# A change to a kernel

A Trainium2 kernel in Tile for eight cores. Each change is traced through the code before it is run; then its result is given, and at the end why.

## The inputs

From the reference program:

~~~python
kernel_name = 'mk_adaln_d1_jaxref_r8_658952'
_drawn_inputs = setup_float32
def setup_float32(seed: int=0):
    np.random.seed(seed)
    _w = jnp.asarray
    def _L0_attn_setup():
        import jax, jax.numpy as jnp
        import numpy as np
        D = 128
        key = jax.random.key(0)
        k0, k1, k2, k3 = jax.random.split(key, 4)
        x = jax.random.normal(k0, (4, 256, D), dtype=jnp.float32)
        Wk = jax.random.normal(k1, (D, D), dtype=jnp.float32) * 0.02
        Wq = jax.random.normal(k2, (D, D), dtype=jnp.float32) * 0.02
        Wv = jax.random.normal(k3, (D, D), dtype=jnp.float32) * 0.02
        return {'x': x, 'Wk': Wk, 'Wq': Wq, 'Wv': Wv}
    _L0_attn_in = _L0_attn_setup()
    def _L0_ffn_setup():
        import jax, jax.numpy as jnp
        import numpy as np
        B, S, H, E, K = (2, 128, 128, 8, 2)
        F = 4 * H
        key = jax.random.key(0)
        ks = jax.random.split(key, 8)
        std = 0.02
        return {'x': jax.random.normal(ks[0], (B, S, H), jnp.float32), 'gate_w': jax.random.normal(ks[1], (E, H), jnp.float32) * (std / np.sqrt(H)), 'gate_bias': jnp.zeros((E,), jnp.float32), 'Wu': jax.random.normal(ks[2], (E, F, H), jnp.float32) * std, 'bu': jnp.zeros((E, F), jnp.float32), 'Wd': jax.random.normal(ks[3], (E, H, F), jnp.float32) * std, 'bd': jnp.zeros((E, H), jnp.float32), 'sWu': jax.random.normal(ks[4], (F, H), jnp.float32) * std, 'sbu': jnp.zeros((F,), jnp.float32), 'sWd': jax.random.normal(ks[5], (H, F), jnp.float32) * std, 'sbd': jnp.zeros((H,), jnp.float32)}
    _L0_ffn_in = _L0_ffn_setup()
    _L0_c = _w((lambda *s: np.random.randn(*s).astype(np.float32) * 0.05)(2, 128))
    _L0_wmod = _w((lambda *s: np.random.randn(*s).astype(np.float32) * 0.05)(128, 6 * 128) * 128 ** (-0.5))
    _d = {'L0_attn_x': _L0_attn_in['x'], 'L0_attn_Wk': _L0_attn_in['Wk'], 'L0_attn_Wq': _L0_attn_in['Wq'], 'L0_attn_Wv': _L0_attn_in['Wv'], 'L0_ffn_gate_w': _L0_ffn_in['gate_w'], 'L0_ffn_gate_bias': _L0_ffn_in['gate_bias'], 'L0_ffn_Wu': _L0_ffn_in['Wu'], 'L0_ffn_bu': _L0_ffn_in['bu'], 'L0_ffn_Wd': _L0_ffn_in['Wd'], 'L0_ffn_bd': _L0_ffn_in['bd'], 'L0_ffn_sWu': _L0_ffn_in['sWu'], 'L0_ffn_sbu': _L0_ffn_in['sbu'], 'L0_ffn_sWd': _L0_ffn_in['sWd'], 'L0_ffn_sbd': _L0_ffn_in['sbd'], 'L0_c': _L0_c, 'L0_wmod': _L0_wmod}
    _x0 = _d['L0_attn_x']
    _d['L0_attn_x'] = jax.random.normal(jax.random.fold_in(jax.random.key(0), 1), (2, 2048, 128), dtype=_x0.dtype)
    del _x0
    return _d
def setup_float32(seed=0):
    import zlib
    import numpy as np
    out = dict(_drawn_inputs(seed))
    spreads = {'L0_ffn_gate_bias': (0.0, 0.352),
     'L0_ffn_bu': (0.0, 0.8),
     'L0_ffn_bd': (0.0, 0.467),
     'L0_ffn_sbu': (0.0, 0.8),
     'L0_ffn_sbd': (0.0, 2.0)}
    factors = {'L0_attn_Wk': 8.0,
     'L0_attn_Wq': 8.0,
     'L0_attn_Wv': 8.0,
     'L0_ffn_gate_w': 5.202,
     'L0_ffn_Wu': 6.016,
     'L0_ffn_Wd': 5.437,
     'L0_ffn_sWu': 8.0,
     'L0_ffn_sWd': 8.0,
     'L0_c': 2.695,
     'L0_wmod': 2.765}
    for name, (base, spread) in spreads.items():
        noise = np.random.default_rng([zlib.crc32(name.encode()), seed]).standard_normal(out[name].shape)
        drawn = base * np.exp(spread * noise) if base else spread * noise
        out[name] = jnp.asarray(drawn.astype(out[name].dtype))
    for name, factor in factors.items():
        out[name] = (out[name] * factor).astype(out[name].dtype)
    return out
def setup_inputs():
    return {k: jnp.asarray(v).astype(jnp.bfloat16) for k, v in setup_float32(0).items()}
~~~

## The kernel

This version passes the check below.

~~~python
import numpy as np
import ml_dtypes
import concourse.bass as bass
from concourse import mybir
from contextlib import ExitStack
BF = mybir.dt.bfloat16
F32 = mybir.dt.float32
I32 = mybir.dt.int32
ALU = mybir.AluOpType
ACTF = mybir.ActivationFunctionType
AX = mybir.AxisListType
NEG = -1e30
def input_shard_spec():
    eight = ("core_a", "core_b", "hbm")
    return {
        "L0_attn_x": ("core_a", None, None),
        "L0_c": ("core_a", None),
        "L0_ffn_Wu": (eight, None, None),
        "L0_ffn_Wd": (eight, None, None),
    }
def _mask_table():
    def tok(i):
        return 256 * (i // 2) + 2 * np.arange(128) + (i % 2)
    t = np.zeros((4, 2, 128, 4, 128), np.float32)
    for j in range(4):
        q = tok(j)
        for i in range(4):
            bad = tok(i)[:, None] > q[None, :]
            t[j, 0, :, i, :] = np.where(bad, NEG, 0.0)
            t[j, 1, :, i, :] = np.where(bad.T, NEG, 0.0)
    return t.reshape(4, 2, 128, 512).astype(ml_dtypes.bfloat16)
def kernel(tc, ins, outs):
    nc = tc.nc
    x = ins["L0_attn_x"][0]
    out = outs[0]
    G8 = [list(range(8))]
    masks = nc.inline_tensor(_mask_table(), name="mask_table")
    with ExitStack() as es:
        cp = es.enter_context(tc.tile_pool(name="cp", bufs=1))
        wp = es.enter_context(tc.tile_pool(name="wp", bufs=3))
        psA = es.enter_context(tc.psum_pool(name="psA", bufs=3))
        psB = es.enter_context(tc.psum_pool(name="psB", bufs=3))
        psO = es.enter_context(tc.psum_pool(name="psO", bufs=2))
        ET = mybir.EngineType
        ALL = {ET.PE, ET.Activation, ET.DVE, ET.Pool, ET.SP}
        manual = ExitStack()
        manual.enter_context(tc.manual_schedule(engines=ALL))
        ident = cp.tile([128, 128], BF, name="ident")
        nc.gpsimd.memset(ident[:], 0.0)
        nc.gpsimd.affine_select(
            out=ident[:], in_=ident[:], compare_op=ALU.not_equal, fill=1.0, base=0,
            pattern=[[-1, 128]], channel_multiplier=1,
        )
        epsT = cp.tile([128, 1], F32, name="epsT")
        nc.gpsimd.memset(epsT[:], 1e-5)
        identP = cp.tile([128, 128], BF, name="identP")
        nc.gpsimd.tensor_scalar(identP[:], ident[:], -1.0 / 128.0, None, ALU.add)
        cT = cp.tile([128, 1], BF, name="cT")
        xg = [cp.tile([128, 4, 128], BF, name=f"xg{g}") for g in range(4)]
        wmod = cp.tile([128, 768], BF, name="wmod")
        wqkv = cp.tile([128, 3, 128], BF, name="wqkv")
        def load_x(eng, g):
            eng.dma_start(
                out=xg[g][:].rearrange("p (b u) d -> p b u d", u=2),
                in_=x[512 * g : 512 * (g + 1), :].rearrange("(b p u) d -> p b u d", p=128, u=2),
            )
        nc.scalar.preload_act_table_set("natural_log_exp_and_others")
        nc.scalar.dma_start(out=cT[:], in_=ins["L0_c"].rearrange("o d -> d o"))
        nc.scalar.dma_start(out=wmod[:], in_=ins["L0_wmod"][:, :])
        nc.scalar.dma_start(out=wqkv[:, 0], in_=ins["L0_attn_Wq"][:, :])
        nc.sync.dma_start(out=wqkv[:, 1], in_=ins["L0_attn_Wk"][:, :])
        pid = nc.sync.partition_id()
        jp = pid % 4
        xqb = cp.tile([128, 4, 128], BF, name="xqb")
        nc.sync.dma_start(
            out=xqb[:],
            in_=x[:, :].rearrange("(s b p u) d -> b u p s d", s=4, b=2, u=2)[bass.ds(jp // 2, 1), bass.ds(jp % 2, 1)].rearrange(
                "b u p s d -> (b u p) s d"
            ),
        )
        load_x(nc.sync, 0)
        load_x(nc.sync, 1)
        mk = cp.tile([128, 512], BF, name="mk")
        nc.sync.dma_start(out=mk[:], in_=masks[bass.ds(jp, 1), 0, :, :].rearrange("o p f -> (o p) f"))
        load_x(nc.sync, 2)
        wun = cp.tile([128, 4, 128], BF, name="wun")
        nc.sync.dma_start(out=wun[:], in_=ins["L0_ffn_Wu"][0].rearrange("(n p) d -> p n d", p=128))
        wdn = cp.tile([128, 512], BF, name="wdn")
        nc.sync.dma_start(out=wdn[:], in_=ins["L0_ffn_Wd"][0])
        load_x(nc.sync, 3)
        swun = cp.tile([128, 4, 128], BF, name="swun")
        nc.sync.dma_start(out=swun[:], in_=ins["L0_ffn_sWu"][:, :].rearrange("(n p) d -> p n d", p=128))
        swdn = cp.tile([128, 512], BF, name="swdn")
        nc.sync.dma_start(out=swdn[:], in_=ins["L0_ffn_sWd"][:, :])
        nc.gpsimd.dma_start(out=wqkv[:, 2], in_=ins["L0_attn_Wv"][:, :])
        misc = cp.tile([44, 128], BF, name="misc")
        nc.gpsimd.dma_start(out=misc[0:32, :], in_=ins["L0_ffn_bu"][:, :].rearrange("e (n p) -> (e n) p", p=128))
        nc.gpsimd.dma_start(out=misc[32:36, :], in_=ins["L0_ffn_sbu"][:].rearrange("(n p) -> n p", p=128))
        nc.gpsimd.dma_start(out=misc[36:44, :], in_=ins["L0_ffn_gate_w"][:, :])
        bd9 = cp.tile([9, 128], BF, name="bd9")
        nc.gpsimd.dma_start(out=bd9[0:8, :], in_=ins["L0_ffn_bd"][:, :])
        nc.gpsimd.dma_start(out=bd9[8:9, :], in_=ins["L0_ffn_sbd"][:].unsqueeze(0))
        gbias = cp.tile([128, 8], BF, name="gbias")
        nc.gpsimd.dma_start(out=gbias[:], in_=ins["L0_ffn_gate_bias"][:].unsqueeze(0).to_broadcast([128, 8]))
        ident32 = cp.tile([128, 128], F32, name="ident32")
        nc.gpsimd.tensor_copy(ident32[:], ident[:])
        wt = cp.tile([128, 4, 9], F32, name="wt")
        nc.gpsimd.memset(wt[:, :, 8:9], 0.1)
        def stats(src, pairs, name):
            t = cp.tile([128, pairs, 6], F32, name=f"st_{name}")
            for b in range(pairs):
                nc.vector.bn_stats(t[:, b], src(b).rearrange("p u d -> p d u"))
            return t
        def rstd(t, pairs, name):
            r = cp.tile([128, pairs, 2], F32, name=f"rs_{name}")
            nc.scalar.activation(r[:], t[:, :, 2::3], ACTF.Ln, scale=1.0 / 128.0, bias=epsT[:])
            nc.scalar.activation(r[:], r[:], ACTF.Exp, scale=-0.5)
            return r
        def normalise(eng, dst, src, st, rs, i):
            b, u = divmod(i, 2)
            eng.tensor_scalar(dst, src, st[:, b, 1 + 3 * u : 2 + 3 * u], rs[:, b, u : u + 1], ALU.subtract, ALU.mult)
        def scale4(dst, src, r):
            nc.vector.tensor_tensor(dst[:], src[:], r[:].rearrange("p b u -> p (b u)").unsqueeze(2).to_broadcast([128, 4, 128]), ALU.mult)
        wz = cp.tile([128, 512], BF, name="wz")
        nc.vector.memset(wz[:], 0.0)
        ones = cp.tile([128, 1], BF, name="ones")
        nc.vector.memset(ones[:], 1.0)
        pwarm = psA.tile([128, 512], F32, name="pwarm", tag="a")
        def warm(n, w=128):
            for _ in range(n):
                nc.tensor.matmul(pwarm[:, 0:w], lhsT=wz[:, 0:128], rhs=wz[:, 0:w], start=True, stop=True)
        xT = [cp.tile([128, 512], BF, name=f"xT{g}") for g in range(4)]
        z = [cp.tile([128, 4, 128], BF, name=f"z{g}") for g in range(4)]
        st = [None] * 4
        rs = [None] * 4
        def kstats(g):
            st[g] = stats(lambda b: xg[g][:, 2 * b : 2 * b + 2, :], 2, f"k{g}")
        def tr4(src):
            pz = psB.tile([128, 512], BF, name="pz", tag="b")
            for i in range(4):
                nc.tensor.transpose(pz[:, i * 128 : (i + 1) * 128], src[:, i], ident[:])
            return pz
        def trw(up, dn):
            pt = psB.tile([128, 1024], BF, name="pt", tag="b")
            for n in range(4):
                nc.tensor.transpose(pt[:, n * 128 : (n + 1) * 128], up[:, n, :], ident[:])
            for n in range(4):
                nc.tensor.transpose(pt[:, 512 + n * 128 : 512 + (n + 1) * 128], dn[:, n * 128 : (n + 1) * 128], ident[:])
            return pt
        ee = cp.tile([128, 3], F32, name="ee")
        warm(6, 512)
        nc.scalar.activation(ee[:, 0:1], cT[:], ACTF.Exp, scale=-1.0)
        nc.vector.tensor_scalar(ee[:, 1:2], ee[:, 0:1], 1.0, None, ALU.add)
        nc.vector.reciprocal(ee[:, 2:3], ee[:, 1:2])
        sc = cp.tile([128, 1], BF, name="sc")
        nc.vector.tensor_tensor(sc[:], ee[:, 2:3], cT[:], ALU.mult)
        pc = psB.tile([128, 8], F32, name="pc", tag="b")
        for n, idx in enumerate((1, 0, 3, 4)):
            nc.tensor.matmul(pc[:, n : n + 1], lhsT=wmod[:, idx * 128 : (idx + 1) * 128], rhs=sc[:], start=True, stop=True)
        warm(4)
        mods = cp.tile([128, 4], F32, name="mods")
        nc.vector.tensor_scalar(mods[:, 0:4:3], pc[:, 0:4:3], 1.0, None, ALU.add)
        nc.vector.tensor_copy(mods[:, 1:3], pc[:, 1:3])
        TP = cp.tile([128, 128], BF, name="TP")
        nc.vector.tensor_scalar(TP[:], identP[:], mods[:, 0:1], None, ALU.mult)
        sab = cp.tile([128, 128], BF, name="sab")
        nc.gpsimd.tensor_copy(sab[:], mods[:, 1:2].to_broadcast([128, 128]))
        scb = cp.tile([128, 128], BF, name="scb")
        nc.gpsimd.tensor_copy(scb[:], sc[:].to_broadcast([128, 128]))
        pw = psB.tile([128, 512], F32, name="pw", tag="b")
        nc.tensor.matmul(pw[:, 0:128], lhsT=wqkv[:, 0], rhs=TP[:], start=True, stop=True)
        nc.tensor.matmul(pw[:, 128:256], lhsT=wqkv[:, 1], rhs=TP[:], start=True, stop=True)
        nc.tensor.matmul(pw[:, 256:257], lhsT=wqkv[:, 0], rhs=sab[:, 0:1], start=True, stop=True)
        AA = cp.tile([128, 257], BF, name="AA")
        warm(3)
        stq = stats(lambda b: xqb[:, 2 * b : 2 * b + 2, :], 2, "q")
        rsq = rstd(stq, 2, "q")
        nc.scalar.copy(AA[:], pw[:, 0:257])
        pM = psB.tile([128, 132], F32, name="pM", tag="b")
        nc.tensor.matmul(pM[:, 0:128], lhsT=AA[:, 0:128], rhs=AA[:, 128:256], start=True, stop=True)
        nc.tensor.matmul(pM[:, 128:129], lhsT=AA[:, 128:256], rhs=AA[:, 256:257], start=True, stop=True)
        M = cp.tile([128, 128], BF, name="M")
        m0 = cp.tile([128, 1], F32, name="m0")
        pzx0 = tr4(xg[0])
        warm(3)
        zq = cp.tile([128, 4, 128], BF, name="zq")
        for i in range(4):
            r = rsq[:, i // 2, i % 2 : i % 2 + 1]
            if i == 3:
                nc.scalar.mul(zq[:, i], xqb[:, i], r)
            else:
                nc.vector.tensor_scalar(zq[:, i], xqb[:, i], r, None, ALU.mult)
        nc.scalar.mul(M[:], pM[:, 0:128], 1.0 / np.sqrt(128.0))
        nc.scalar.mul(m0[:], pM[:, 128:129], 1.0 / np.sqrt(128.0))
        pzq = tr4(zq)
        warm(3)
        kstats(0)
        zqT = cp.tile([128, 512], BF, name="zqT")
        nc.vector.tensor_copy(zqT[:], pzq[:])
        nc.scalar.copy(xT[0][:], pzx0[:])
        rs[0] = rstd(st[0], 2, "k0")
        pG = psB.tile([128, 512], F32, name="pG", tag="b")
        nc.tensor.matmul(pG[:], lhsT=M[:], rhs=zqT[:], start=True, stop=True)
        G = cp.tile([128, 512], BF, name="G")
        nc.scalar.activation(G[:], pG[:], ACTF.Identity, bias=m0[:])
        pz1 = tr4(xg[1])
        pwv = psB.tile([128, 512], F32, name="pwv", tag="b")
        nc.tensor.matmul(pwv[:, 0:128], lhsT=TP[:], rhs=wqkv[:, 2], start=True, stop=True)
        nc.tensor.matmul(pwv[:, 128:256], lhsT=sab[:], rhs=wqkv[:, 2], start=True, stop=True)
        nc.tensor.matmul(pwv[:, 256:384], lhsT=scb[:], rhs=wmod[:, 256:384], start=True, stop=True)
        nc.tensor.matmul(pwv[:, 384:512], lhsT=scb[:], rhs=wmod[:, 640:768], start=True, stop=True)
        scale4(z[0], xg[0], rs[0])
        wvs = cp.tile([128, 512], F32, name="wvs")
        nc.vector.tensor_copy(wvs[:], pwv[:])
        gab = cp.tile([128, 256], F32, name="gab")
        gsg = cp.tile([128, 256], F32, name="gsg")
        def residual_gate(k):
            c = slice(128 * k, 128 * k + 128)
            w = wvs[:, 256 + 128 * k : 384 + 128 * k]
            nc.gpsimd.tensor_scalar(gsg[:, c], w, 0.0, 2.0, ALU.is_ge, ALU.mult)
            nc.gpsimd.tensor_scalar(gsg[:, c], gsg[:, c], -1.0, None, ALU.add)
            nc.gpsimd.tensor_tensor(gab[:, c], w, gsg[:, c], ALU.mult)
            nc.gpsimd.tensor_scalar(gab[:, c], gab[:, c], 0.25, None, ALU.max)
            nc.gpsimd.tensor_tensor(gab[:, c], gab[:, c], gsg[:, c], ALU.mult)
        WV = cp.tile([128, 128], BF, name="WV")
        cst = cp.tile([128, 128], F32, name="cst")
        xqc = cp.tile([128, 4, 128], F32, name="xqc")
        residual_gate(0)
        nc.gpsimd.tensor_tensor(WV[:], wvs[:, 0:128], gab[:, 0:128], ALU.mult)
        nc.gpsimd.tensor_tensor(cst[:], wvs[:, 128:256], gab[:, 0:128], ALU.mult)
        for s in range(4):
            nc.gpsimd.tensor_tensor(xqc[:, s], xqb[:, s], cst[:], ALU.add)
        poA = psO.tile([128, 258], F32, name="poA", tag="o")
        poB = psO.tile([128, 258], F32, name="poB", tag="o")
        def scores(ps, g, i, W):
            blk = slice(i * 128, (i + 1) * 128)
            nc.tensor.matmul(ps[:, 0:128], lhsT=ident[:], rhs=mk[:, blk], start=True, stop=False)
            nc.tensor.matmul(ps[:, 0:128], lhsT=xT[g][:, blk], rhs=G[:, g * 128 : (g + 1) * 128], start=False, stop=True)
            if W > 128:
                nc.tensor.matmul(ps[:, 128:W], lhsT=xT[g][:, blk], rhs=G[:, (g + 1) * 128 : 512], start=True, stop=True)
        def pv(g, i, pT):
            first, last = (g == 0 and i == 0), i == 3
            zi = z[g][:, i]
            for s in range(g, 4):
                po, c = (poA if s < 2 else poB), s % 2
                p = pT[:, (s - g) * 128 : (s - g + 1) * 128]
                nc.tensor.matmul(po[:, c * 128 : (c + 1) * 128], lhsT=zi, rhs=p, start=first and c == 0, stop=False)
                nc.tensor.matmul(po[:, 256 + c : 257 + c], lhsT=p, rhs=ones[:], start=False, stop=(s == g and last and c == 1))
        h2T = cp.tile([128, 512], BF, name="h2T")
        h2T32 = cp.tile([128, 512], F32, name="h2T32")
        x2 = cp.tile([128, 4, 128], F32, name="x2")
        lg = cp.tile([128, 4, 8], F32, name="lg")
        rl = cp.tile([128, 4], F32, name="rl")
        def after(po, h):
            sl = slice(2 * h, 2 * h + 2)
            oz = cp.tile([128, 2, 128], BF, name=f"oz{h}")
            (nc.vector.tensor_copy if h == 0 else nc.scalar.copy)(oz[:].rearrange("p s q -> p (s q)"), po[:, 0:256])
            nc.vector.reciprocal(rl[:, sl], po[:, 256:258])
            pa = psB.tile([128, 2, 128], F32, name="pa", tag="b")
            for k in range(2):
                nc.tensor.matmul(pa[:, k], lhsT=oz[:, k], rhs=WV[:], start=True, stop=True)
            yield
            for k in range(2):
                nc.vector.scalar_tensor_tensor(x2[:, 2 * h + k], pa[:, k], rl[:, 2 * h + k : 2 * h + k + 1], xqc[:, 2 * h + k], ALU.mult, ALU.add)
            st2 = stats(lambda b: x2[:, sl, :], 1, f"x2{h}")
            yield
            rs2 = rstd(st2, 1, f"x2{h}")
            if h == 1:
                dum = cp.tile([128, 2], F32, name="dum")
                nc.scalar.activation(dum[:], rs2[:, 0], ACTF.Tanh)
            yield
            z2 = cp.tile([128, 2, 128], F32, name=f"zz{h}")
            pz2 = psB.tile([128, 256], F32, name="pz2", tag="b")
            for k in range(2):
                normalise(nc.vector, z2[:, k], x2[:, 2 * h + k], st2, rs2, k)
                nc.tensor.transpose(pz2[:, k * 128 : (k + 1) * 128], z2[:, k], ident32[:])
            cols = slice(256 * h, 256 * (h + 1))
            if h == 1:
                nc.scalar.activation(h2T[:, cols], pz2[:], ACTF.Identity, scale=mods[:, 3:4], bias=mods[:, 2:3])
            nc.vector.tensor_scalar(h2T32[:, cols], pz2[:], mods[:, 3:4], mods[:, 2:3], ALU.mult, ALU.add)
            if h == 0:
                nc.vector.tensor_copy(h2T[:, cols], h2T32[:, cols])
            pl = psB.tile([128, 2, 8], F32, name="pl", tag="b")
            for k in range(2):
                nc.tensor.matmul(pl[:, k], lhsT=h2T32[:, cols][:, k * 128 : (k + 1) * 128], rhs=mT[:, 36:44], start=True, stop=True)
            nc.vector.tensor_tensor(lg[:, sl], pl[:], gbias[:].unsqueeze(1).to_broadcast([128, 2, 8]), ALU.add)
            yield
        mine = cp.tile([128, 1024], BF, name="mine")
        every = cp.tile([128, 8, 1024], BF, name="every")
        shw = cp.tile([128, 1024], BF, name="shw")
        mT = cp.tile([128, 44], F32, name="mT")
        units = [(0, [i]) for i in range(4)] + [(1, [i]) for i in range(4)] + [(2, [0, 1]), (2, [2, 3]), (3, [0, 1, 2, 3])]
        pss = {}
        pts = {}
        def unit_scores(n):
            g, blocks = units[n]
            W = 128 * (4 - g)
            ps = psA.tile([128, 512], F32, name="ps", tag="a")
            for k, i in enumerate(blocks):
                scores(ps[:, k * W : (k + 1) * W], g, i, W)
            pss[n] = ps
        def unit_exp(n):
            g, blocks = units[n]
            W = 128 * (4 - g) * len(blocks)
            pT = cp.tile([128, 512], BF, name=f"pT{n}")
            i = blocks[0]
            if g < 2:
                nc.scalar.activation(pT[:, 0:W], pss[n][:, 0:W], ACTF.Exp, scale=rs[g][:, i // 2, i % 2 : i % 2 + 1])
            else:
                nc.scalar.activation(pT[:, 0:W], pss[n][:, 0:W], ACTF.Exp)
            pts[n] = pT
        def unit_pv(n):
            g, blocks = units[n]
            W = 128 * (4 - g)
            for k, i in enumerate(blocks):
                pv(g, i, pts[n][:, k * W : (k + 1) * W])
        unit_scores(0)
        unit_exp(0)
        kstats(1)
        nc.vector.tensor_copy(xT[1][:], pz1[:])
        unit_scores(1)
        unit_exp(1)
        rs[1] = rstd(st[1], 2, "k1")
        unit_scores(2)
        unit_exp(2)
        unit_pv(0)
        scale4(z[1], xg[1], rs[1])
        unit_scores(3)
        unit_exp(3)
        ptm = trw(wun, wdn)
        nc.vector.tensor_copy(mine[:], ptm[:])
        unit_pv(1)
        with tc.collective(replica_groups=G8, shared_outs=[every[:]], sems=1) as cc:
            (recv,) = cc.sems
            inc = cc.remote_dma_broadcast_einops(every[:], mine[:], remote_sem=recv, repeat="R p f -> S p R f")
            cc.wait_inc(recv, inc, acquire=[every[:]])
        unit_scores(4)
        unit_exp(4)
        kstats(2)
        rs[2] = rstd(st[2], 2, "k2")
        unit_pv(2)
        scale4(z[2], xg[2], rs[2])
        unit_scores(5)
        unit_exp(5)
        pz2_ = tr4(z[2])
        nc.vector.tensor_copy(xT[2][:], pz2_[:])
        unit_pv(3)
        unit_scores(6)
        unit_exp(6)
        kstats(3)
        rs[3] = rstd(st[3], 2, "k3")
        unit_pv(4)
        scale4(z[3], xg[3], rs[3])
        unit_scores(7)
        unit_exp(7)
        pz3 = tr4(z[3])
        nc.vector.tensor_copy(xT[3][:], pz3[:])
        unit_pv(5)
        unit_scores(8)
        unit_exp(8)
        unit_pv(6)
        unit_scores(9)
        unit_exp(9)
        unit_pv(7)
        A = after(poA, 0)
        B = after(poB, 1)
        next(A)
        unit_scores(10)
        unit_exp(10)
        pm = psB.tile([128, 48], BF, name="pm", tag="b")
        nc.tensor.transpose(pm[:, 0:44], misc[0:44, :], ident[0:44, 0:44])
        nc.vector.tensor_copy(mT[:], pm[:, 0:44])
        next(A)
        unit_pv(8)
        next(A)
        unit_pv(9)
        unit_pv(10)
        next(B)
        next(A)
        next(B)
        pts_ = trw(swun, swdn)
        next(B)
        nc.vector.tensor_copy(shw[:], pts_[:])
        next(B)
        residual_gate(1)
        manual.close()
        sel = cp.tile([128, 4, 8], F32, name="sel")
        m8 = cp.tile([128, 4, 8], F32, name="m8")
        for s in range(4):
            nc.vector.max(m8[:, s], lg[:, s])
        nc.vector.tensor_tensor(sel[:], lg[:], m8[:, :, 1:2].to_broadcast([128, 4, 8]), ALU.is_ge)
        th = cp.tile([128, 4, 8], F32, name="th")
        nc.scalar.activation(th[:], lg[:], ACTF.Tanh, scale=0.5)
        nc.vector.tensor_scalar(th[:], th[:], 0.5, 0.5, ALU.mult, ALU.add)
        nc.vector.tensor_tensor(th[:], th[:], sel[:], ALU.mult)
        sm = cp.tile([128, 4], F32, name="sm")
        nc.vector.tensor_reduce(sm[:], th[:], AX.X, ALU.add)
        nc.vector.tensor_scalar(sm[:], sm[:], 1e-6, None, ALU.add)
        nc.vector.reciprocal(sm[:], sm[:])
        nc.vector.tensor_tensor(wt[:, :, 0:8], th[:], sm[:].unsqueeze(2).to_broadcast([128, 4, 8]), ALU.mult)
        wb = cp.tile([128, 4, 9], BF, name="wb")
        nc.vector.tensor_copy(wb[:], wt[:])
        acc = cp.tile([128, 4, 128], F32, name="acc")
        def up(W, bias, c0, n, a1):
            for k in range(4):
                pu = psA.tile([128, 512], F32, name="pu", tag="a")
                nc.tensor.matmul(pu[:, 0:n], lhsT=W[:, k * 128 : (k + 1) * 128], rhs=h2T[:, c0 : c0 + n], start=True, stop=True)
                nc.scalar.activation(a1[:, k, 0:n], pu[:, 0:n], ACTF.Gelu, bias=bias[:, k : k + 1])
        def down(W, a1, py, slots):
            for s in range(slots):
                for n in range(4):
                    nc.tensor.matmul(
                        py[:, s], lhsT=a1[:, n, s * 128 : (s + 1) * 128], rhs=W[:, 512 + n * 128 : 512 + (n + 1) * 128],
                        start=(n == 0), stop=(n == 3),
                    )
        for e in [8] + list(range(7)):
            W = shw[:] if e == 8 else every[:, e, :]
            a1 = wp.tile([128, 4, 512], BF, name="a1", tag="a1")
            up(W, mT[:, 4 * e : 4 * e + 4], 0, 512, a1)
            if e == 8:
                pwt = psB.tile([9, 512], BF, name="pwt", tag="b")
                for s in range(4):
                    nc.tensor.transpose(pwt[:, s * 128 : (s + 1) * 128], wb[:, s], ident[:])
                wT = cp.tile([9, 512], BF, name="wT")
                nc.vector.tensor_copy(wT[:], pwt[:])
                pbd = psB.tile([128, 4, 128], F32, name="pbd", tag="b")
                for s in range(4):
                    nc.tensor.matmul(pbd[:, s], lhsT=wT[:, s * 128 : (s + 1) * 128], rhs=bd9[:], start=True, stop=True)
                nc.vector.tensor_copy(acc[:], pbd[:])
            py = psO.tile([128, 4, 128], F32, name="py", tag="o")
            down(W, a1, py, 4)
            for s in range(4):
                nc.vector.scalar_tensor_tensor(acc[:, s], py[:, s], wt[:, s, e : e + 1], acc[:, s], ALU.mult, ALU.add)
        W = every[:, 7, :]
        W1 = cp.tile([128, 1024], BF, name="W1")
        nc.vector.tensor_copy(W1[:, 0:512], W[:, 0:512])
        nc.vector.tensor_tensor(
            W1[:, 512:1024].rearrange("p (n h) -> p n h", h=128), W[:, 512:1024].rearrange("p (n h) -> p n h", h=128),
            gab[:, 128:256].unsqueeze(1).to_broadcast([128, 4, 128]), ALU.mult,
        )
        nc.vector.tensor_tensor(acc[:], acc[:], gab[:, 128:256].unsqueeze(1).to_broadcast([128, 4, 128]), ALU.mult)
        nc.vector.tensor_tensor(acc[:], acc[:], x2[:], ALU.add)
        res = [cp.tile([128, 2, 128], BF, name=f"res{h}") for h in range(2)]
        full = [cp.tile([128, 2, 8, 128], BF, name=f"full{h}") for h in range(2)]
        for h in range(2):
            a1 = wp.tile([128, 4, 256], BF, name="a1", tag="a1")
            up(W1, mT[:, 28:32], 256 * h, 256, a1)
            py = psO.tile([128, 2, 128], F32, name="py", tag="o")
            down(W1, a1, py, 2)
            for k in range(2):
                s = 2 * h + k
                nc.vector.scalar_tensor_tensor(res[h][:, k], py[:, k], wt[:, s, 7:8], acc[:, s], ALU.mult, ALU.add)
        with tc.collective(replica_groups=G8, shared_outs=[full[0][:], full[1][:]], sems=2) as cc:
            incs = [
                cc.remote_dma_broadcast_einops(full[h][:], res[h][:], remote_sem=cc.sems[h], repeat="R p s d -> S p s R d")
                for h in range(2)
            ]
            for h in range(2):
                cc.wait_inc(cc.sems[h], incs[h], acquire=[full[h][:]])
        for h in range(2):
            for b in range(2):
                for k in range(2):
                    s = 2 * h + k
                    eng = nc.sync if k == 0 else nc.scalar
                    eng.dma_start(
                        out=out[b, 512 * s : 512 * (s + 1), :].rearrange("(k p u) d -> p k u d", p=128, u=2),
                        in_=full[h][:, k, b * 4 : (b + 1) * 4, :].rearrange("p (k u) d -> p k u d", u=2),
                    )
~~~

## The check

Each version is built for the chip and then run in the instruction-level simulator with its race detector on. The run must end, and the outputs must be finite and agree with the reference within bounds. A version can fail by a data race, a semaphore race, a deadlock, NaN or inf, wrong values, a read of memory that it has not written, or a refusal by the build. The simulator fills memory that was never written with NaN and refuses most reads of bytes that still belong to an earlier tile. Tile gives a tile its slot at its first write; tiles of one tag take their slots in the order in which the code first writes them, while other ready work may be reordered; a deadlock over slots is found when the kernel is built.

## Change 1, to the kernel above

~~~diff
--- before.py
+++ after.py
@@ -119,18 +119,16 @@
         def normalise(eng, dst, src, st, rs, i):
             b, u = divmod(i, 2)
             eng.tensor_scalar(dst, src, st[:, b, 1 + 3 * u : 2 + 3 * u], rs[:, b, u : u + 1], ALU.subtract, ALU.mult)
-        def scale4(dst, src, r):
-            nc.vector.tensor_tensor(dst[:], src[:], r[:].rearrange("p b u -> p (b u)").unsqueeze(2).to_broadcast([128, 4, 128]), ALU.mult)
         wz = cp.tile([128, 512], BF, name="wz")
         nc.vector.memset(wz[:], 0.0)
-        ones = cp.tile([128, 1], BF, name="ones")
-        nc.vector.memset(ones[:], 1.0)
         pwarm = psA.tile([128, 512], F32, name="pwarm", tag="a")
         def warm(n, w=128):
             for _ in range(n):
                 nc.tensor.matmul(pwarm[:, 0:w], lhsT=wz[:, 0:128], rhs=wz[:, 0:w], start=True, stop=True)
         xT = [cp.tile([128, 512], BF, name=f"xT{g}") for g in range(4)]
-        z = [cp.tile([128, 4, 128], BF, name=f"z{g}") for g in range(4)]
+        V = [cp.tile([128, 4, 129], BF, name=f"V{g}") for g in range(4)]
+        for g in range(4):
+            nc.vector.memset(V[g][:, :, 128:129], 1.0)
         st = [None] * 4
         rs = [None] * 4
         def kstats(g):
@@ -154,35 +152,43 @@
         nc.vector.reciprocal(ee[:, 2:3], ee[:, 1:2])
         sc = cp.tile([128, 1], BF, name="sc")
         nc.vector.tensor_tensor(sc[:], ee[:, 2:3], cT[:], ALU.mult)
+        sc2 = cp.tile([128, 128], BF, name="sc2")
+        nc.vector.tensor_scalar(sc2[:], sc[:].to_broadcast([128, 128]), 2.0, None, ALU.mult)
         pc = psB.tile([128, 8], F32, name="pc", tag="b")
         for n, idx in enumerate((1, 0, 3, 4)):
             nc.tensor.matmul(pc[:, n : n + 1], lhsT=wmod[:, idx * 128 : (idx + 1) * 128], rhs=sc[:], start=True, stop=True)
-        warm(4)
         mods = cp.tile([128, 4], F32, name="mods")
         nc.vector.tensor_scalar(mods[:, 0:4:3], pc[:, 0:4:3], 1.0, None, ALU.add)
         nc.vector.tensor_copy(mods[:, 1:3], pc[:, 1:3])
+        pg = psB.tile([128, 256], F32, name="pg", tag="b")
+        nc.tensor.matmul(pg[:, 0:128], lhsT=sc2[:], rhs=wmod[:, 256:384], start=True, stop=True)
+        nc.tensor.matmul(pg[:, 128:256], lhsT=sc2[:], rhs=wmod[:, 640:768], start=True, stop=True)
         TP = cp.tile([128, 128], BF, name="TP")
         nc.vector.tensor_scalar(TP[:], identP[:], mods[:, 0:1], None, ALU.mult)
         sab = cp.tile([128, 128], BF, name="sab")
         nc.gpsimd.tensor_copy(sab[:], mods[:, 1:2].to_broadcast([128, 128]))
-        scb = cp.tile([128, 128], BF, name="scb")
-        nc.gpsimd.tensor_copy(scb[:], sc[:].to_broadcast([128, 128]))
+        stq = stats(lambda b: xqb[:, 2 * b : 2 * b + 2, :], 2, "q")
+        rsq = rstd(stq, 2, "q")
         pw = psB.tile([128, 512], F32, name="pw", tag="b")
         nc.tensor.matmul(pw[:, 0:128], lhsT=wqkv[:, 0], rhs=TP[:], start=True, stop=True)
         nc.tensor.matmul(pw[:, 128:256], lhsT=wqkv[:, 1], rhs=TP[:], start=True, stop=True)
         nc.tensor.matmul(pw[:, 256:257], lhsT=wqkv[:, 0], rhs=sab[:, 0:1], start=True, stop=True)
         AA = cp.tile([128, 257], BF, name="AA")
-        warm(3)
-        stq = stats(lambda b: xqb[:, 2 * b : 2 * b + 2, :], 2, "q")
-        rsq = rstd(stq, 2, "q")
         nc.scalar.copy(AA[:], pw[:, 0:257])
+        gab = cp.tile([128, 256], F32, name="gab")
+        gsg = cp.tile([128, 256], F32, name="gsg")
+        ga2 = cp.tile([128, 256], F32, name="ga2")
+        pgs = cp.tile([128, 256], F32, name="pgs")
+        nc.vector.tensor_copy(pgs[:], pg[:])
+        nc.vector.scalar_tensor_tensor(ga2[:, 0:128], pgs[:, 0:128], -1.0, pgs[:, 0:128], ALU.mult, ALU.max)
+        nc.vector.tensor_scalar(gsg[:, 0:128], pgs[:, 0:128], 0.0, 0.5, ALU.is_ge, ALU.subtract)
+        nc.vector.scalar_tensor_tensor(gab[:, 0:128], ga2[:, 0:128], 0.5, gsg[:, 0:128], ALU.max, ALU.mult)
         pM = psB.tile([128, 132], F32, name="pM", tag="b")
         nc.tensor.matmul(pM[:, 0:128], lhsT=AA[:, 0:128], rhs=AA[:, 128:256], start=True, stop=True)
         nc.tensor.matmul(pM[:, 128:129], lhsT=AA[:, 128:256], rhs=AA[:, 256:257], start=True, stop=True)
         M = cp.tile([128, 128], BF, name="M")
         m0 = cp.tile([128, 1], F32, name="m0")
         pzx0 = tr4(xg[0])
-        warm(3)
         zq = cp.tile([128, 4, 128], BF, name="zq")
         for i in range(4):
             r = rsq[:, i // 2, i % 2 : i % 2 + 1]
@@ -192,46 +198,43 @@
                 nc.vector.tensor_scalar(zq[:, i], xqb[:, i], r, None, ALU.mult)
         nc.scalar.mul(M[:], pM[:, 0:128], 1.0 / np.sqrt(128.0))
         nc.scalar.mul(m0[:], pM[:, 128:129], 1.0 / np.sqrt(128.0))
+        pwv = psB.tile([128, 256], F32, name="pwv", tag="b")
+        nc.tensor.matmul(pwv[:, 0:128], lhsT=TP[:], rhs=wqkv[:, 2], start=True, stop=True)
+        nc.tensor.matmul(pwv[:, 128:256], lhsT=sab[:], rhs=wqkv[:, 2], start=True, stop=True)
         pzq = tr4(zq)
-        warm(3)
         kstats(0)
         zqT = cp.tile([128, 512], BF, name="zqT")
         nc.vector.tensor_copy(zqT[:], pzq[:])
         nc.scalar.copy(xT[0][:], pzx0[:])
         rs[0] = rstd(st[0], 2, "k0")
+        WV = cp.tile([128, 128], BF, name="WV")
+        nc.vector.tensor_tensor(WV[:], pwv[:, 0:128], gab[:, 0:128], ALU.mult)
+        cst = cp.tile([128, 128], F32, name="cst")
+        nc.vector.tensor_tensor(cst[:], pwv[:, 128:256], gab[:, 0:128], ALU.mult)
+        warm(3)
         pG = psB.tile([128, 512], F32, name="pG", tag="b")
         nc.tensor.matmul(pG[:], lhsT=M[:], rhs=zqT[:], start=True, stop=True)
         G = cp.tile([128, 512], BF, name="G")
         nc.scalar.activation(G[:], pG[:], ACTF.Identity, bias=m0[:])
-        pz1 = tr4(xg[1])
-        pwv = psB.tile([128, 512], F32, name="pwv", tag="b")
-        nc.tensor.matmul(pwv[:, 0:128], lhsT=TP[:], rhs=wqkv[:, 2], start=True, stop=True)
-        nc.tensor.matmul(pwv[:, 128:256], lhsT=sab[:], rhs=wqkv[:, 2], start=True, stop=True)
-        nc.tensor.matmul(pwv[:, 256:384], lhsT=scb[:], rhs=wmod[:, 256:384], start=True, stop=True)
-        nc.tensor.matmul(pwv[:, 384:512], lhsT=scb[:], rhs=wmod[:, 640:768], start=True, stop=True)
-        scale4(z[0], xg[0], rs[0])
-        wvs = cp.tile([128, 512], F32, name="wvs")
-        nc.vector.tensor_copy(wvs[:], pwv[:])
-        gab = cp.tile([128, 256], F32, name="gab")
-        gsg = cp.tile([128, 256], F32, name="gsg")
-        def residual_gate(k):
-            c = slice(128 * k, 128 * k + 128)
-            w = wvs[:, 256 + 128 * k : 384 + 128 * k]
-            nc.gpsimd.tensor_scalar(gsg[:, c], w, 0.0, 2.0, ALU.is_ge, ALU.mult)
-            nc.gpsimd.tensor_scalar(gsg[:, c], gsg[:, c], -1.0, None, ALU.add)
-            nc.gpsimd.tensor_tensor(gab[:, c], w, gsg[:, c], ALU.mult)
-            nc.gpsimd.tensor_scalar(gab[:, c], gab[:, c], 0.25, None, ALU.max)
-            nc.gpsimd.tensor_tensor(gab[:, c], gab[:, c], gsg[:, c], ALU.mult)
-        WV = cp.tile([128, 128], BF, name="WV")
-        cst = cp.tile([128, 128], F32, name="cst")
         xqc = cp.tile([128, 4, 128], F32, name="xqc")
-        residual_gate(0)
-        nc.gpsimd.tensor_tensor(WV[:], wvs[:, 0:128], gab[:, 0:128], ALU.mult)
-        nc.gpsimd.tensor_tensor(cst[:], wvs[:, 128:256], gab[:, 0:128], ALU.mult)
         for s in range(4):
             nc.gpsimd.tensor_tensor(xqc[:, s], xqb[:, s], cst[:], ALU.add)
-        poA = psO.tile([128, 258], F32, name="poA", tag="o")
-        poB = psO.tile([128, 258], F32, name="poB", tag="o")
+        nc.gpsimd.tensor_scalar(gsg[:, 128:256], pgs[:, 128:256], 0.0, 0.5, ALU.is_ge, ALU.subtract)
+        nc.gpsimd.tensor_scalar(ga2[:, 128:256], pgs[:, 128:256], -1.0, None, ALU.mult)
+        nc.gpsimd.tensor_tensor(ga2[:, 128:256], ga2[:, 128:256], pgs[:, 128:256], ALU.max)
+        nc.gpsimd.tensor_scalar(ga2[:, 128:256], ga2[:, 128:256], 0.5, None, ALU.max)
+        nc.gpsimd.tensor_tensor(gab[:, 128:256], ga2[:, 128:256], gsg[:, 128:256], ALU.mult)
+        def values(g):
+            pv_ = psB.tile([128, 4, 128], F32, name="pv_", tag="b")
+            for i in range(4):
+                nc.tensor.matmul(pv_[:, i], lhsT=xT[g][:, i * 128 : (i + 1) * 128], rhs=WV[:], start=True, stop=True)
+            return pv_
+        def values_out(g, pv_):
+            nc.vector.tensor_tensor(
+                V[g][:, :, 0:128], pv_[:], rs[g][:].rearrange("p b u -> p (b u)").unsqueeze(2).to_broadcast([128, 4, 128]), ALU.mult
+            )
+        poA = psO.tile([128, 2, 129], F32, name="poA", tag="o")
+        poB = psO.tile([128, 2, 129], F32, name="poB", tag="o")
         def scores(ps, g, i, W):
             blk = slice(i * 128, (i + 1) * 128)
             nc.tensor.matmul(ps[:, 0:128], lhsT=ident[:], rhs=mk[:, blk], start=True, stop=False)
@@ -240,12 +243,12 @@
                 nc.tensor.matmul(ps[:, 128:W], lhsT=xT[g][:, blk], rhs=G[:, (g + 1) * 128 : 512], start=True, stop=True)
         def pv(g, i, pT):
             first, last = (g == 0 and i == 0), i == 3
-            zi = z[g][:, i]
             for s in range(g, 4):
                 po, c = (poA if s < 2 else poB), s % 2
-                p = pT[:, (s - g) * 128 : (s - g + 1) * 128]
-                nc.tensor.matmul(po[:, c * 128 : (c + 1) * 128], lhsT=zi, rhs=p, start=first and c == 0, stop=False)
-                nc.tensor.matmul(po[:, 256 + c : 257 + c], lhsT=p, rhs=ones[:], start=False, stop=(s == g and last and c == 1))
+                nc.tensor.matmul(
+                    po[:, c], lhsT=pT[:, (s - g) * 128 : (s - g + 1) * 128], rhs=V[g][:, i],
+                    start=first and c == 0, stop=(s == g and last and c == 1),
+                )
         h2T = cp.tile([128, 512], BF, name="h2T")
         h2T32 = cp.tile([128, 512], F32, name="h2T32")
         x2 = cp.tile([128, 4, 128], F32, name="x2")
@@ -253,15 +256,9 @@
         rl = cp.tile([128, 4], F32, name="rl")
         def after(po, h):
             sl = slice(2 * h, 2 * h + 2)
-            oz = cp.tile([128, 2, 128], BF, name=f"oz{h}")
-            (nc.vector.tensor_copy if h == 0 else nc.scalar.copy)(oz[:].rearrange("p s q -> p (s q)"), po[:, 0:256])
-            nc.vector.reciprocal(rl[:, sl], po[:, 256:258])
-            pa = psB.tile([128, 2, 128], F32, name="pa", tag="b")
+            nc.vector.reciprocal(rl[:, sl], po[:, :, 128])
             for k in range(2):
-                nc.tensor.matmul(pa[:, k], lhsT=oz[:, k], rhs=WV[:], start=True, stop=True)
-            yield
-            for k in range(2):
-                nc.vector.scalar_tensor_tensor(x2[:, 2 * h + k], pa[:, k], rl[:, 2 * h + k : 2 * h + k + 1], xqc[:, 2 * h + k], ALU.mult, ALU.add)
+                nc.vector.scalar_tensor_tensor(x2[:, 2 * h + k], po[:, k, 0:128], rl[:, 2 * h + k : 2 * h + k + 1], xqc[:, 2 * h + k], ALU.mult, ALU.add)
             st2 = stats(lambda b: x2[:, sl, :], 1, f"x2{h}")
             yield
             rs2 = rstd(st2, 1, f"x2{h}")
@@ -289,100 +286,84 @@
         every = cp.tile([128, 8, 1024], BF, name="every")
         shw = cp.tile([128, 1024], BF, name="shw")
         mT = cp.tile([128, 44], F32, name="mT")
-        units = [(0, [i]) for i in range(4)] + [(1, [i]) for i in range(4)] + [(2, [0, 1]), (2, [2, 3]), (3, [0, 1, 2, 3])]
+        units = [(g, i) for g in range(4) for i in range(4)]
         pss = {}
         pts = {}
         def unit_scores(n):
-            g, blocks = units[n]
+            g, i = units[n]
+            pss[n] = psA.tile([128, 512], F32, name="ps", tag="a")
+            scores(pss[n], g, i, 128 * (4 - g))
+        def unit_exp(n):
+            g, i = units[n]
             W = 128 * (4 - g)
-            ps = psA.tile([128, 512], F32, name="ps", tag="a")
-            for k, i in enumerate(blocks):
-                scores(ps[:, k * W : (k + 1) * W], g, i, W)
-            pss[n] = ps
-        def unit_exp(n):
-            g, blocks = units[n]
-            W = 128 * (4 - g) * len(blocks)
-            pT = cp.tile([128, 512], BF, name=f"pT{n}")
-            i = blocks[0]
-            if g < 2:
-                nc.scalar.activation(pT[:, 0:W], pss[n][:, 0:W], ACTF.Exp, scale=rs[g][:, i // 2, i % 2 : i % 2 + 1])
-            else:
-                nc.scalar.activation(pT[:, 0:W], pss[n][:, 0:W], ACTF.Exp)
-            pts[n] = pT
+            pts[n] = wp.tile([128, 512], BF, name="pT", tag="pT", bufs=8)
+            nc.scalar.activation(pts[n][:, 0:W], pss[n][:, 0:W], ACTF.Exp, scale=rs[g][:, i // 2, i % 2 : i % 2 + 1])
         def unit_pv(n):
-            g, blocks = units[n]
-            W = 128 * (4 - g)
-            for k, i in enumerate(blocks):
-                pv(g, i, pts[n][:, k * W : (k + 1) * W])
-        unit_scores(0)
-        unit_exp(0)
+            pv(*units[n], pts[n])
+        def unit(n, lag=3):
+            if n < 16:
+                unit_scores(n)
+                unit_exp(n)
+            if n >= lag:
+                unit_pv(n - lag)
+        A = after(poA, 0)
+        B = after(poB, 1)
+        unit(0)
         kstats(1)
+        pz1 = tr4(xg[1])
         nc.vector.tensor_copy(xT[1][:], pz1[:])
-        unit_scores(1)
-        unit_exp(1)
+        unit(1)
+        pv0 = values(0)
+        values_out(0, pv0)
         rs[1] = rstd(st[1], 2, "k1")
-        unit_scores(2)
-        unit_exp(2)
-        unit_pv(0)
-        scale4(z[1], xg[1], rs[1])
-        unit_scores(3)
-        unit_exp(3)
+        unit(2)
+        pv1 = values(1)
+        kstats(2)
+        rs[2] = rstd(st[2], 2, "k2")
+        unit(3)
+        values_out(1, pv1)
+        pz2_ = tr4(xg[2])
+        nc.vector.tensor_copy(xT[2][:], pz2_[:])
+        unit(4)
+        kstats(3)
+        rs[3] = rstd(st[3], 2, "k3")
         ptm = trw(wun, wdn)
         nc.vector.tensor_copy(mine[:], ptm[:])
-        unit_pv(1)
         with tc.collective(replica_groups=G8, shared_outs=[every[:]], sems=1) as cc:
             (recv,) = cc.sems
             inc = cc.remote_dma_broadcast_einops(every[:], mine[:], remote_sem=recv, repeat="R p f -> S p R f")
             cc.wait_inc(recv, inc, acquire=[every[:]])
-        unit_scores(4)
-        unit_exp(4)
-        kstats(2)
-        rs[2] = rstd(st[2], 2, "k2")
-        unit_pv(2)
-        scale4(z[2], xg[2], rs[2])
-        unit_scores(5)
-        unit_exp(5)
-        pz2_ = tr4(z[2])
-        nc.vector.tensor_copy(xT[2][:], pz2_[:])
-        unit_pv(3)
-        unit_scores(6)
-        unit_exp(6)
-        kstats(3)
-        rs[3] = rstd(st[3], 2, "k3")
-        unit_pv(4)
-        scale4(z[3], xg[3], rs[3])
-        unit_scores(7)
-        unit_exp(7)
-        pz3 = tr4(z[3])
+        unit(5)
+        pv2 = values(2)
+        values_out(2, pv2)
+        unit(6)
+        pz3 = tr4(xg[3])
         nc.vector.tensor_copy(xT[3][:], pz3[:])
-        unit_pv(5)
-        unit_scores(8)
-        unit_exp(8)
-        unit_pv(6)
-        unit_scores(9)
-        unit_exp(9)
-        unit_pv(7)
-        A = after(poA, 0)
-        B = after(poB, 1)
-        next(A)
-        unit_scores(10)
-        unit_exp(10)
+        unit(7)
+        pv3 = values(3)
+        values_out(3, pv3)
+        unit(8)
+        unit(9)
         pm = psB.tile([128, 48], BF, name="pm", tag="b")
         nc.tensor.transpose(pm[:, 0:44], misc[0:44, :], ident[0:44, 0:44])
         nc.vector.tensor_copy(mT[:], pm[:, 0:44])
+        unit(10)
         next(A)
-        unit_pv(8)
         next(A)
-        unit_pv(9)
-        unit_pv(10)
-        next(B)
+        unit(11)
+        unit(12)
+        unit(13)
         next(A)
-        next(B)
+        unit(14)
+        unit(15)
+        unit(16)
+        unit(17)
+        unit(18)
         pts_ = trw(swun, swdn)
-        next(B)
         nc.vector.tensor_copy(shw[:], pts_[:])
         next(B)
-        residual_gate(1)
+        next(B)
+        next(B)
         manual.close()
         sel = cp.tile([128, 4, 8], F32, name="sel")
         m8 = cp.tile([128, 4, 8], F32, name="m8")
~~~

### Trace

1. The diff, hunk by hunk.
 - Helpers: `scale4`, `ones`, `z` go. `V[g]`, `[128, 4, 129]` bf16, arrives with column 128 set to 1.0.
 - Head: `sc2`, `pg` (tag b), `pgs`, `ga2` arrive; `scb`, `wvs`, `residual_gate` and several `warm` calls go. `stq`/`rsq` move ahead of `pw`.
 - `pwv` shrinks to 256 columns and moves ahead of `pzq`. `WV` and `cst` move to VectorE.
 - `values`/`values_out` arrive; `poA`/`poB` become `[128, 2, 129]`; `pv` swaps its operands.
 - `after` loses its first yield, `oz` and `pa`.
 - `units` becomes 16 pairs; `pT` becomes a tag in `wp` with `bufs=8`; the main sequence is rewritten, including the collective's place.

2. Does the gate keep its value? The old code gave sign(w)·max(|w|, 0.25). Now `sc2` is twice `sc`, exact in bf16, so `pg` holds 2w on every partition, because all 128 columns of `sc2` are equal. `scalar_tensor_tensor(ga2, pgs, -1.0, pgs, mult, max)` gives |2w|. `is_ge` then `subtract` 0.5 gives +0.5 or -0.5. `max` 0.5 times that gives sign(w)·max(|w|, 0.25). The GpSimd half reaches the same through four plain instructions, and it reads `pgs`, which is SBUF, so the Trainium skill's ban on GpSimd in PSUM ("PSUM — Partial Sum Buffer") is respected. The halves write disjoint columns 0:128 and 128:256, and the second is read only near the end as `gab[:, 128:256]`.

3. Operands. `WV` and `cst` each take one PSUM input (`pwv`) and one SBUF input (`gab`); `values_out` takes `pv_` from PSUM and `rs[g]` from SBUF; `after` takes `po` from PSUM with `rl` and `xqc` in SBUF. No VectorE instruction has two PSUM tensors, and the gate reads `pgs` rather than `pg` twice for just that reason. All start at partition 0. `V[g][:, i]` starts at 258·i bytes, a multiple of the two-byte element.

4. Is the algebra of the values right? `pwv[:, 0:128]` is TP.T @ Wv, and `TP` carries `identP`, that is I - 1/128, so raw x times `WV` is centred. `values` computes `xT[g]` block transposed times `WV`: tokens by 128. `values_out` multiplies row (token, i) by `rs[g]` flattened to four, block i matching (i//2, i%2). For g = 2 and 3 `xT` used to hold scaled z; it now holds raw x, and `unit_exp` applies `scale=rs[g][...]` for every g. The mask -1e30 gets multiplied by a positive rstd near 1, which still yields exp = 0. Each unit holds one block, so one per-partition scale suffices.

5. `pv`: `lhsT` is pT (keys by queries), `rhs` is V (keys by 129), so the output is queries by 129, with column 128 the sum of p. `after` divides `po[:, k, 0:128]` by `po[:, :, 128]` and adds `xqc`; the former `oz @ WV` is already inside V, and the gate inside `WV`. The layout of `x2` stays queries by d.

6. Do accumulation bits hold? `po` takes 2·129·4 = 1032 bytes, one bank. Trip g=0, i=0: s=0 has start=True and clears the bank; s=1 has start=False and finds clear bits, so it overwrites; s=2 starts `poB`, s=3 overwrites. Later trips only add. A middle trip g=1, i=2 touches s=1, 2, 3, all False. Stops fall at g=1, i=3, s=1 and g=3, i=3, s=3. The Trainium skill's PSUM page describes this idiom: first_mm on the first matmul only, with disjoint columns. No second start hits either bank.

7. First writes before reads. `V[0]` is written by `values_out(0)` before `unit(2)`, and first read by `unit(3)` (pv of unit 0). `V[1]`: `values_out(1)` follows `unit(3)`; first read is `unit(7)`. `V[2]`: after `unit(5)`; first read `unit(11)`. `V[3]`: after `unit(7)`; first read `unit(15)`. `xT[1]` precedes `unit(4)`, `xT[2]` precedes `values(2)` and `unit(8)`, `xT[3]` precedes `values(3)` and `unit(12)`. `rs[1]` precedes `unit(4)`; `rs[2]`, `rs[3]` come even earlier than needed. `unit(16)` to `unit(18)` run pv 13, 14, 15 only.

8. When does `after` read `po`? `next(A)` follows `unit(10)`, which issues pv of unit 7, the last with g = 1 and the last writer of `poA` (g = 2 starts at s = 2). `next(B)` follows pv 15. `after` has three yields, and A and B are each advanced three times, so every segment runs. `mT` is filled before `unit(10)`, ahead of A's third segment.

9. Can the three psB slots lock up under fixed engine order? First writes: `pc`, `pg`, `pw` fill the slots. `pM` needs `pc`, released by the `mods` reads. `pzx0` and `pwv` need `pw` (freed by `AA`) and `pg` (freed by the `pgs` copy). That copy sits on VectorE after `stq`, which needs only the `xqb` load; `AA` on ScalarE follows `rsq`, which needs `stq`. Neither depends on a later PE instruction. `pzq` needs `pM`, freed by `M` and `m0`; these follow `zq[3]`, which needs `rsq` and `xqb`. `pG` needs one of `pzx0`, `pwv`, `pzq`; their readers `xT[0]`, `WV`/`cst`, `zqT` all sit before any `pG` reader. No cycle there.

10. Main section, tag b: `pz1`, `pv0`, `pv1`, `pz2_`, `ptm`, `pv2`, `pz3`, `pv3`, `pm`, then A's `pz2`, `pl`, then `pts_`, B's `pz2`, `pl`. The longest held is `pv1`: allocated before `unit(3)`, read by `values_out(1)` after it. Between, VectorE does `kstats(2)` and PE does scores and pv 0, needing `V[0]`, already issued. `pz2_` finds `pz1` and `pv0` released. Every other reader is the next VectorE instruction in the code.

11. Tag a: `pwarm` is last written by `warm(3)` ahead of `pG`; then `ps` tiles 0 to 15 each release after their exp, the fourth needing only earlier ScalarE work. Tag pT: eight slots with a lag of three; `unit(8)` reuses the slot of pT 0, whose pv ran in `unit(3)`. psO: `poA` and `poB` hold both until A's and B's first segments; `py` comes later.

12. Collective: `mine` is copied from `ptm` just before, and its waits stay inside the block. GpSimd's remaining gate and `xqc` work is issued earlier, so nothing in the manual section queues behind it there. Names `ones`, `z`, `scb`, `wvs`, `scale4` have no reader left. SBUF growth is negligible: V replaces z and eight pT tiles replace eleven.

13. Weighing: values, bits, generator counts, slots and read order all close. The riskiest new access is the 129-column accumulation in `poA`/`poB` with one start per bank, closed by `start=first and c == 0`. What remains is builder acceptance of `bufs=8` on a tile call and of `max` on GpSimd, which the printed lines do not contradict. The expectation is that the version will pass.

Verdict before the run: it passes the check (chance of passing: 88 in 100).

### Result

The version was refused by the build.

~~~text
AssertionError: tensor_tensor on nc.gpsimd: max with in0 dt.float32, in1 dt.float32 and out dt.float32 has no Pool-engine datapath: with a floating-point out the Pool engine runs only pow, or add, subtract and mult on floating-point inputs (neuron-cc: NCC_IBIR766 "the Pool engine only supports pow/add/subtract/mult for float TensorTensor", or NCC_IXCG966 / NCC_IXCG083 when in0 is a 32- or 64-bit integer); use nc.vector.tensor_tensor
~~~

## Trying a fix

The message refuses a `tensor_tensor` on `nc.gpsimd` with `max` and float32 on in0, in1 and out: for a floating-point output the Pool engine runs only pow, add, subtract and mult. The only printed match is the line change 1 added, `nc.gpsimd.tensor_tensor(ga2[:, 128:256], ga2[:, 128:256], pgs[:, 128:256], ALU.max)`, which takes |2w| as the larger of -2w and 2w. Step 13 left `max` on GpSimd open. The old `residual_gate` multiplied by the sign instead and used `max` only in `tensor_scalar` against a constant. A repair on GpSimd must form the magnitude without a two-tensor `max`. Multiplying `pgs` by `gsg` (±0.5) gives |w|; a floor of 0.25, then a doubling, restores max(|2w|, 0.5). This keeps the half on GpSimd, off VectorE's queue. The other `max` tensor operation, for columns 0:128, runs on VectorE.

~~~diff
--- before.py
+++ after.py
@@ -221,7 +221,7 @@
             nc.gpsimd.tensor_tensor(xqc[:, s], xqb[:, s], cst[:], ALU.add)
         nc.gpsimd.tensor_scalar(gsg[:, 128:256], pgs[:, 128:256], 0.0, 0.5, ALU.is_ge, ALU.subtract)
-        nc.gpsimd.tensor_scalar(ga2[:, 128:256], pgs[:, 128:256], -1.0, None, ALU.mult)
-        nc.gpsimd.tensor_tensor(ga2[:, 128:256], ga2[:, 128:256], pgs[:, 128:256], ALU.max)
-        nc.gpsimd.tensor_scalar(ga2[:, 128:256], ga2[:, 128:256], 0.5, None, ALU.max)
+        nc.gpsimd.tensor_tensor(ga2[:, 128:256], pgs[:, 128:256], gsg[:, 128:256], ALU.mult)
+        nc.gpsimd.tensor_scalar(ga2[:, 128:256], ga2[:, 128:256], 0.25, None, ALU.max)
+        nc.gpsimd.tensor_scalar(ga2[:, 128:256], ga2[:, 128:256], 2.0, None, ALU.mult)
         nc.gpsimd.tensor_tensor(gab[:, 128:256], ga2[:, 128:256], gsg[:, 128:256], ALU.mult)
         def values(g):
~~~

The three lines use only a float `tensor_tensor` with mult and `tensor_scalar` with max or mult, forms the passing kernel already ran on GpSimd. Scaling by 0.5 and 2.0 is exact, so `gab` keeps its value, and `gsg` is written before it is read. No tile, slot or instruction is added. A hidden fault may follow in lines not yet built: `bufs=8` on the `pT` tile, the 129-column accumulation, or the order of the psB slots. The slot order closes on recounting. Chance of passing: 83 in 100.

The patched version passed the check.

The run confirms that the fault is cured for the check and that `bufs=8`, the 129-column accumulation and the slot order were accepted; the patched version was not run on a chip. GpSimd keeps its gate half, and nothing is given up. VectorE was another place to mend. The forecast's "forms the passing kernel already ran on GpSimd" is false for `2.0, None, ALU.mult`: there `mult` was only a `tensor_scalar`'s second operation.

## Why change 1 failed

The rule comes from the message: the operation counts together with the dtypes, so a `tensor_tensor` on the Pool engine with a floating-point output is limited to pow, or to add, subtract and mult on floating-point inputs, even where all its operands are in SBUF, as they are here. Before the change these lines were protected by `residual_gate`, which formed the absolute value as a product with the sign and took its floor against a constant. On VectorE the first half may compare two tensors.

On a chip. The build refuses this version, so no program exists and nothing reaches a chip.

The trace in hindsight. Step 2 went wrong. It says the GpSimd half works "through four plain instructions" and tests only that `pgs` is in SBUF. There are five, and the two-tensor `ALU.max` among them was never tested as an operation of that engine. Step 3 tests operands of VectorE and the start of the matmul operand `V[g][:, i]`, and no GpSimd instruction.

Step 13 did name "`max` on GpSimd" as open, then set it aside because the printed lines "do not contradict" it; no contradiction is not support. The printed code gave a warning, since the old `residual_gate` never used `max` between two tensors on Pool. The message settles it.

Step 10 is also loose: B's `pz2` is read by ScalarE first, through `ACTF.Identity` into `h2T`, not only by VectorE. The patched version keeps that and passed.

Step 12 is wrong that the collective's "waits stay inside the block". `cc.wait_inc` as called here only declares the count that `recv` will gain: it executes nothing and holds no engine. The wait falls, among other places, on this core's later accesses to `every`, which are the expert reads after `manual.close()`. This has no part in the refusal, and the patched version keeps it.

To carry over. When a change writes a new `tensor_tensor` on `nc.gpsimd`, check its ALU operation with the dtypes as well as its memory: for float tiles `max` of two tensors is refused, while `tensor_scalar` with `max` against a constant built here.
